# Four-layer graph neural network over 6250 nodes and 106250 edges

A Trainium2 kernel in raw Bass, and a series of changes to it. Each change is traced through the code, then its result is given.

The edges are cut into 880 steps of up to 128 edges, and each step belongs to one block of 128 destination nodes. For layers 1 to 3 the pool queue gathers source rows from `table` into 40 slots of `ring`, the vector engine compares node numbers with `dst_tab` to make one-hot matrices, the scalar engine weighs them in the first two of these sums, and the tensor engine multiplies them with the gathered rows into one of four PSUM banks. The vector engine's `add_sum` then adds each product to its block in `A`, over 22 turns of 40 slots. Counting semaphores such as `used`, `sum_added` and `hot_w` order the engines against each other. Within one engine, `Chain` increments a semaphore on an instruction and waits for that count before the next one.

## The inputs

The reference program's inputs, by name, type and shape:

~~~text
x: float32 [6250, 256]
src: int32 [106250]
dst: int32 [106250]
edge_weight: float32 [106250]
L0_gnn_weight: float32 [256, 256]
L0_gnn_bias: float32 [256]
L1_gnn_W: float32 [256, 256]
L1_gnn_b: float32 [256]
L1_gnn_mag_w: float32 [1, 256]
L1_gnn_mag_b: float32 [1]
L1_gnn_attn_w: float32 [1, 512]
L2_gnn_W: float32 [256, 256]
L2_gnn_a: float32 [1, 512]
L3_gnn_w_neigh: float32 [256, 256]
L3_gnn_w_self: float32 [256, 256]
L3_gnn_b_self: float32 [256]
~~~

## The kernel

This version passes the check below. Parts that the changes do not touch are left out, as marked.

~~~python
from contextlib import ExitStack
import concourse.bass as bass
from concourse import mybir
P = 128
F32 = mybir.dt.float32
BF16 = mybir.dt.bfloat16
I32 = mybir.dt.int32
ALU = mybir.AluOpType
ACT = mybir.ActivationFunctionType
AX = mybir.AxisListType
N, D, E = 6250, 256, 106250
NB = -(-N // P)
TAIL = N - (NB - 1) * P
ET = -(-E // P)
EC = -(-ET // P)
W = D + 3
AUX, AUX2, AUX3 = D, D + 1, D + 2
RING = 16
HALF = RING // 2
S_REAL = ET + NB - 1
ITERS = -(-S_REAL // RING)
S = ITERS * RING
assert S - S_REAL <= 1
SH = S // 2
UN = 7
IX_EACH = 2 * (ITERS + 1)
assert ITERS % 2 == 1
assert NB % UN == 0 and SH <= 512 and TAIL > 96
OUTER = NB // UN
ACC_BANKS = 4
SLOTS = 40
GR = 20
NG = S // GR
TURNS = S // SLOTS
BATCH = 5
HOTS = 10
CMP = 10
SUBS = GR // BATCH
OWN = 4
BIG = 2e30
CW = S + 4
assert S % SLOTS == 0 and SLOTS == 2 * GR
KEEP = 8
LAST = 64
assert NB <= LAST
FAR = 1 << 20
MIN_NORM, LN_EPS = 1e-15, 1e-5
CLIP = 0.99999988079071044921875
MAX_BALL = 1.0 - 1e-5
LAYERS = 4
def gnn_program(nc, x, src, dst, edge_weight, w0, bias0, w1, b1, mag_w, mag_b, attn_w, w2, a2,
                w_neigh, w_self, b_self, out):
    with ExitStack() as ctx:
        def sb(name, shape, dt=F32):
            return ctx.enter_context(nc.sbuf_tensor(name, shape, dt))
        sems = {}
        def sem(name):
            if name not in sems:
                sems[name] = ctx.enter_context(nc.semaphore(name))
            return sems[name]
        X = sb("X", [P, NB, D])
        H = sb("H", [P, NB, W])
        A = sb("A", [P, NB, W])
        G = sb("G", [P, RING, W])
# ... lines 65 to 109 left out
        table = nc.dram_tensor("table", [NB * P, W], F32, kind="Internal").ap()
        rows_dram = nc.dram_tensor("rows_dram", [S, P], BF16, kind="Internal").ap()
        cuts_dram = nc.dram_tensor("cuts_dram", [S, P + 1], BF16, kind="Internal").ap()
        links_dram = nc.dram_tensor("links_dram", [3, CW], BF16, kind="Internal").ap()
        own_dram = nc.dram_tensor("own_dram", [P, S], F32, kind="Internal").ap()
        x_dram = nc.dram_tensor("x_dram", [NB * P, D], F32, kind="Internal").ap()
        sums_dram = nc.dram_tensor("sums_dram", [NB, P, W], F32, kind="Internal").ap()
        psum = ctx.enter_context(nc.psum_tensor("psum", [P, 8, 512], F32))
        hot_bank = [psum[:, 6 + h, :].bitcast(BF16).rearrange("p (k e) -> p k e", k=HALF) for h in range(2)]
        iota_psum = psum[:, 6, P:2 * P]
        turned = [psum[:, k % 4, 0:D] for k in range(UN)]
        product = [psum[:, 4 + k % 4, 0:D] for k in range(UN)]
        ncol = {}
        def col(name):
            if name not in ncol:
                ncol[name] = len(ncol)
                assert len(ncol) <= 36
            return cols[:, ncol[name], :]
        def colb(name, b):
            c = col(name)
            return c[:, bass.ds(b, 1)]
        a_flat = A[:, :, :].rearrange("p b w -> p (b w)")
        h_flat = H[:, :, :].rearrange("p b w -> p (b w)")
# ... lines 133 to 138 left out
        RSW = NG * (P + 1)
# ... lines 140 to 207 left out
        FULL = (ET - 1) // P
        WHOLE = ET - 1 - FULL * P
        REST = E - (ET - 1) * P
        def block_of(eng, v):
            return nc.s_assert_within(eng.snap(v & (LAST - 1)), 0, NB - 1,
                                      skip_runtime_bounds_check_because="set-up clamps the steps' blocks to NB - 1")
        def blocks_at(engine, first, n):
            return nc.values_load_multi_w_load_instructions(
                block_tab[0:1, bass.ds(first, n)], engines=(engine,), min_val=0, max_val=NB - 1,
                skip_runtime_bounds_check_because="set-up clamps the steps' blocks to NB - 1")[1]
        block = ctx.enter_context(nc.Block())
        def sweep(eng, chain, step, then=None):
            with eng.Fori(0, OUTER) as i:
                for k in range(UN):
                    ins = step(i * UN + k, k)
                ins.then_inc(chain.sem, 1)
            chain.n += OUTER
            eng.wait_ge(chain.sem, chain.n)
        class Chain:
            def __init__(self, eng, name):
                self.eng, self.sem, self.n, self.turn, self.each = eng, sem(name), 0, None, 0
            def __call__(self, ins):
                ins.then_inc(self.sem, 1)
                self.n += 1
                self.eng.wait_ge(self.sem, self.n if self.turn is None else self.turn * self.each + self.n)
            def loop_begin(self, i, each):
                self.turn, self.each, self.first = i, each, self.n
            def loop_end(self, turns):
                assert self.n - self.first == self.each, self.n - self.first
                self.n = self.first + turns * self.each
                self.turn = None
        def landed(eng, i, shift, k):
            eng.wait_ge(sem(f"gathered{k + shift % (2 * RING)}"), i * 16 + 16 * (shift // (2 * RING) + 1))
        def batch_in(eng, q, i, j, ahead=0):
            eng.wait_ge(sem(f"batch_in{j}"), i * (16 * BATCH) + 16 * BATCH * (q * TURNS + 1 + ahead))
        def blk(t, b, lo=0, hi=D):
            return t[:, bass.ds(b, 1), lo:hi].rearrange("p b d -> p (b d)")
        @block.sync
        def _(sp):
            def rows_in(name, dram, t):
                sp.dma_start(t[:, 0:FULL, :], dram[0:FULL * P * P].rearrange("(c p e) -> p c e", c=FULL, p=P)).then_inc(sem("edges_in"), 16)
                sp.dma_start(t[0:WHOLE, FULL, :], dram[FULL * P * P:(ET - 1) * P].rearrange("(p e) -> p e", e=P)).then_inc(sem("edges_in"), 16)
                sp.dma_start(t[WHOLE:WHOLE + 1, FULL, 0:REST], dram[(ET - 1) * P:E].rearrange("(p e) -> p e", p=1)).then_inc(sem("edges_in"), 16)
# ... lines 251 to 264 left out
            sp.dma_start(bias_row["bs"], b_self.rearrange("(p d) -> p d", p=1)).then_inc(sem("weights_in"), 16)
            sp.dma_start(wide["bb"], bias0.rearrange("(p d) -> p d", p=1).to_broadcast([P, D])).then_inc(sem("weights_in"), 16)
            for name, row in (("mag", mag_w), ("at_s", attn_w[:, 0:D]), ("at_t", attn_w[:, D:2 * D])):
                sp.dma_start(wide[name], row.to_broadcast([P, D])).then_inc(sem("vectors_in"), 16)
            sp.dma_start(mag_b_col[:, :], mag_b.rearrange("(p d) -> p d", p=1).to_broadcast([P, 1])).then_inc(sem("weights_in"), 16)
            sp.wait_ge(sem("x_padded"), 1)
            sp.dma_start(X[:, 0:NB - 1, :], x[0:(NB - 1) * P, :].rearrange("(b p) d -> p b d", p=P)).then_inc(sem("x_in"), 16)
            sp.dma_start(X[0:TAIL, NB - 1, :], x[(NB - 1) * P:N, :]).then_inc(sem("x_in"), 16)
            def store_table(layer):
                sp.wait_ge(sem("rows_ready"), layer + 1)
                sp.dma_start(table.rearrange("(b p) w -> p b w", p=P), H[:, :, :]).then_inc(sem("table_stored"), 16)
            def steps_of(first):
                return nc.values_load_multi_w_load_instructions(
                    b_tab[0:1, bass.ds(first, RING)], engines=(mybir.EngineType.SP,), min_val=0, max_val=LAST + NB - 1)[1]
            def store_sum0(i, v, k):
                out_ = sums_dram[bass.ds(block_of(sp, v), 1)]
                sp.wait_ge(sem("added"), i * RING + (ACC_BANKS + k + 1))
                sp.sem_inc(sem("sp_go"), 1)
                sp.dma_start(out_.rearrange("o p w -> (o p) w"), running[:, k % KEEP, :],
                             cond=v >> 6).then_inc(sem(f"stored{k % KEEP}"), 16)
# ... lines 285 to 291 left out
            def sums_back(n):
                sp.dma_start(A[:, :, :], sums_dram.rearrange("b p w -> p b w")).then_inc(sem("sums_back"), 16)
# ... lines 294 to 301 left out
            def keep_x(q):
                sp.wait_ge(sem("x_ready"), q + 1)
                sp.dma_start(x_dram.rearrange("(b p) d -> p b d", p=P), X[:, :, :]).then_inc(sem("x_kept"), 16)
            def x_back(q):
                sp.wait_ge(sem("used"), SLOTS + (q + 1) * S)
                sp.dma_start(X[:, :, :], x_dram.rearrange("(b p) d -> p b d", p=P)).then_inc(sem("x_in"), 16)
# ... lines 308 to 317 left out
            if LAYERS > 1:
# ... lines 319 to 324 left out
                for name, row in (("a_src", a2[:, 0:D]), ("a_dst", a2[:, D:2 * D])):
                    sp.dma_start(wide[name], row.to_broadcast([P, D])).then_inc(sem("vectors_in"), 16)
                x_back(0)
            if LAYERS > 2:
# ... lines 329 to 340 left out
        def _(pool):
# ... lines 342 to 356 left out
            def gathers(q):
                pool.wait_ge(sem("x_kept"), 16 * (q + 1))
                for s in range(S):
                    if s % BATCH == 0:
                        pool.wait_ge(sem("used"), q * S + s + BATCH)
                    pool.indirect_dma_start(ring[:, s % SLOTS, :], None, table,
                                            bass.IndirectOffsetOnAxis(src_tab[:, s:s + 1], 0)
                                            ).then_inc(sem(f"batch_in{s // BATCH % (SLOTS // BATCH)}"), 16)
            def gathers_layer0():
                with pool.Fori(0, ITERS // 2) as i:
                    for g in range(2):
                        gather_group(i, 2 * RING, g * RING, g_of[g], g * RING)
                gather_group(0, 2 * RING, S - RING, G, 0)
# ... lines 370 to 393 left out
        def _(pe):
# ... lines 395 to 422 left out
            def transform(n, weight, bias=None):
                def turn(b, k, j):
                    pe.wait_ge(sem("staged"), j + 1)
                    pe.wait_ge(sem("turned_kept"), j + (UN - 2))
                    for c in range(2):
                        ins = pe.transpose(turned[k][:, c * P:c * P + P], staged[:, k, c * P:c * P + P], ident[:, :])
                    ins.then_inc(sem("turned"), 1)
# ... lines 430 to 444 left out
            def sum_step0(i, each, shift, slots, k):
                pe.wait_ge(sem("hot"), i * each + (shift + k + 1 + 2 * RING))
                pe.wait_ge(sem("added"), i * each + (shift + k + 1))
                landed(pe, i, shift, k)
                pe.matmul(psum[:, k % ACC_BANKS, 0:W], onehot[:, k, :], slots[:, k, :],
                          start=True, stop=True).then_inc(sem("slot_used"), 1)
            def sum_step(q, i, k):
                if q < 2:
                    pe.wait_ge(sem("hot_w"), i * SLOTS + (q * S + GR + k + 1))
                elif k % BATCH == 0:
                    pe.wait_ge(sem("hot_1"), i * (SLOTS // BATCH) + (k // BATCH + 1))
                    batch_in(pe, q, i, k // BATCH)
                pe.wait_ge(sem("sum_added"), i * SLOTS + (q * S + k + 1))
                pe.matmul(psum[:, k % ACC_BANKS, 0:W], hots[:, k % HOTS, :], ring[:, k, :],
                          start=True, stop=True).then_inc(sem("used"), 1)
            def turn_hots(i, shift, par):
                for h in range(2):
# ... lines 462 to 465 left out
                    ins.then_inc(sem("hot_turned"), 1)
            def own_blocks(first):
                vs = nc.values_load_multi_w_load_instructions(
                    b_tab[0:1, bass.ds(first, RING)], engines=(mybir.EngineType.PE,), min_val=0, max_val=LAST + NB - 1)[1]
                return [block_of(pe, v) for v in vs]
            def own_row(i, shift, bs, k):
                if k % HALF == 0:
                    pe.wait_ge(sem("hot_kept"), i * 4 + (shift // HALF + k // HALF + 3))
                pe.wait_ge(sem("own_used"), i * 2 * RING + (shift + k + 1))
                pe.matmul(psum[:, 4 + k % 2, 0:D + 1], oht[:, k, :], blk(H, bs[k], 0, D + 1),
                          start=True, stop=True).then_inc(sem("own_row"), 1)
            def sums_layer0():
                turn_hots(0, 0, 0)
                bs = own_blocks(0)
                for k in range(RING):
                    own_row(0, 0, bs, k)
                with pe.Fori(0, ITERS // 2) as i:
                    for g in range(2):
                        bs = own_blocks(i * 2 * RING + (g + 1) * RING)
                        turn_hots(i, (g + 1) * RING, 1 - g)
                        for k in range(RING):
                            own_row(i, (g + 1) * RING, bs, k)
                            sum_step0(i, 2 * RING, g * RING, g_of[g], k)
                for k in range(RING):
                    sum_step0(0, 2 * RING, S - RING, G, k)
            def own_batch(q, i, h, m, first):
                vs = blocks_at(mybir.EngineType.PE, i * SLOTS + first * BATCH, BATCH)
                if m == 0:
                    pe.wait_ge(sem("own_taken"), i * 2 + (first // SUBS + 1))
                pe.wait_ge(sem("hot_t"), i * (2 * SUBS) + (first + 3))
                for k in range(BATCH):
                    c = m * BATCH + k
                    ins = pe.matmul(psum[:, 4 + h, c * OWN:c * OWN + P], hot_t[:, first % 2, k, :],
                                    u_parts[:, bass.ds(vs[k] * OWN, P)], start=True, stop=True)
                ins.then_inc(sem("own_done"), 1)
            def turn_scores(n):
                pe.wait_ge(sem("scores"), n)
                pe.transpose(psum[0:GR, 4, 0:P], cand, ident[:, :]).then_inc(sem("scores_t"), 1)
            def turn_ends(n):
                pe.wait_ge(sem("ends"), n)
                pe.sem_inc(sem("pe_go"), 1)
                pe.transpose(psum[0:1, 5, 0:GR], run_max[:, P - 1:P], ident[0:GR, 0:GR])
                pe.transpose(psum[0:1, 5, GR:2 * GR], back_max[:, 0:1], ident[0:GR, 0:GR]).then_inc(sem("ends_t"), 1)
            def turn_links(n):
                pe.wait_ge(sem("links"), n)
                pe.sem_inc(sem("pe_go"), 1)
                pe.transpose(psum[0:GR, 6, 0:1], link_in, ident[0:1, 0:1])
                pe.transpose(psum[0:GR, 6, 1:2], link_out, ident[0:1, 0:1]).then_inc(sem("links_t"), 1)
            def turn_maxima(n):
                pe.wait_ge(sem("maxima"), n)
                pe.sem_inc(sem("pe_go"), 1)
                pe.transpose(psum[:, 7, 0:GR], run_max, ident[0:GR, 0:GR]).then_inc(sem("maxima_t"), 1)
            def spread_fade(n):
                pe.wait_ge(sem("fade"), n)
                pe.sem_inc(sem("pe_go"), 1)
                pe.matmul(psum[:, 7, P:P + 1], ones0, fade, start=True, stop=True).then_inc(sem("fade_t"), 1)
            def softmax_sums():
                pe.wait_ge(sem("links_in"), 16 * 5)
                pe.wait_ge(sem("ones0"), 1)
                pe.matmul(psum[:, 7, 2 * P:2 * P + NG], ones0, dst_tab[0:1, 0:S:GR],
                          start=True, stop=True).then_inc(sem("first_dst"), 1)
                turn_scores(1)
                turn_ends(1)
                turn_links(1)
                turn_maxima(1)
                spread_fade(1)
                def turn(i, last):
                    for h in range(2):
                        on = not (last and h)
                        n = i * 2 + (h + 2)
                        for k in range(GR):
                            sum_step(0, i, h * GR + k)
                            if on and k == 8:
                                turn_scores(n)
                            if on and k == 10:
                                turn_ends(n)
                            if on and k == 12:
                                turn_links(n)
                            if on and k == 14:
                                turn_maxima(n)
                        if on:
                            spread_fade(n)
                for i in range(TURNS):
                    turn(i, i == TURNS - 1)
            def scored_sums():
                pe.wait_ge(sem("u_parts"), 1)
                for m in range(SUBS):
                    own_batch(1, 0, 0, m, m)
                def turn(i, last):
                    for h in range(2):
                        for k in range(GR):
                            sum_step(1, i, h * GR + k)
                            if not (last and h) and k in (4, 8, 12, 15):
                                m = (4, 8, 12, 15).index(k)
                                own_batch(1, i, 1 - h, m, SUBS + h * SUBS + m)
                for i in range(TURNS):
                    turn(i, i == TURNS - 1)
            def plain_sums():
                for i in range(TURNS):
                    for k in range(SLOTS):
                        sum_step(2, i, k)
            sums_layer0()
            transform(0, wT["w0T"])
            if LAYERS > 1:
                transform(1, wT["w1T"], bias_row["b1"])
                softmax_sums()
            if LAYERS > 2:
                transform(2, wT["w2T"])
# ... lines 574 to 579 left out
        def _(act):
            chain = Chain(act, "act_step")
            def func(out_, in_, f, **kw):
                kw.setdefault("bias", zero_col[:, 0:1])
                return act.activation(out_, in_, f, **kw)
# ... lines 585 to 588 left out
            def keep_turned(n):
                with act.Fori(0, OUTER) as i:
                    for k in range(UN):
                        act.wait_ge(sem("turned"), i * UN + (n * NB + k + 1))
                        act.wait_ge(sem("product_kept"), i * UN + (n * NB + k + 1))
                        act.copy(vT[:, k, :], turned[k]).then_inc(sem("turned_kept"), 1)
            def indices(i, each, shift, half, ix0=0):
                act.wait_ge(sem("slot_used"), i * each + (shift + half * HALF + HALF))
                act.copy(ix[:, ix0 + half * HALF:ix0 + half * HALF + HALF],
                         src_tab[:, bass.ds(i * each + (shift + half * HALF), HALF)]).then_inc(sem("ix_ready"), 1)
            def weigh0(i, each, shift, k, par=0):
                act.wait_ge(sem("slot_used"), i * each + (shift + k + 1 + RING))
                func(onehot[:, k, :], plain_of[par][:, k, :], ACT.Identity,
                     scale=coef[:, k:k + 1]).then_inc(sem("hot"), 1)
# ... lines 603 to 608 left out
            def weigh(q, i, t):
                if t % CMP == 0:
                    act.wait_ge(sem("equal_in"), i * (SLOTS // CMP) + (q * (S // CMP) + t // CMP + 1))
                act.wait_ge(sem("used"), i * SLOTS + (SLOTS + q * S + t + 1 - HOTS))
                func(hots[:, t % HOTS, :], equal[:, t % GR, :], ACT.Identity,
                     scale=cg[t // GR][:, t % GR:t % GR + 1]).then_inc(sem("hot_w"), 1)
            def dst_rows_in(i, first):
                act.wait_ge(sem("hot_t"), i * (2 * SUBS) + (first + 1))
                act.sem_inc(sem("act_go"), 1)
                m = first % 2
                act.dma_start(dst_rows[:, m, :, :],
                              rows_dram[bass.ds(i * SLOTS + first * BATCH, BATCH), :].rearrange("(o k) e -> o k e", o=1)
                              .to_broadcast([P, BATCH, P])).then_inc(sem(f"dst_rows{m}"), 16)
            def weighted(q):
                if q == 1:
# ... lines 624 to 626 left out
                group_coefs(q, 0, 0)
                def turn(i, last):
                    for h in range(2):
                        for k in range(GR):
                            if q == 1 and k in (0, 3, 7, 11) and not (last and h):
                                dst_rows_in(i, SUBS + h * SUBS + (0, 3, 7, 11).index(k))
                            weigh(q, i, h * GR + k)
                        if not (last and h):
                            group_coefs(q, i, h + 1)
                for i in range(TURNS):
                    turn(i, i == TURNS - 1)
            def rstd(n):
                act.wait_ge(sem("var_ready"), n + 1)
                func(col("std"), mv[:, :, 1], ACT.Sqrt, bias=tiny[:, 0:1]).then_inc(sem("std_ready"), 1)
# ... lines 641 to 665 left out
            def keep_hots(i, shift):
                for h in range(2):
                    act.wait_ge(sem("hot_turned"), i * 4 + (shift // HALF + h + 1))
                    act.wait_ge(sem("own_row"), i * 2 * RING + (shift + h * HALF + HALF))
                    act.copy(oht[:, h * HALF:h * HALF + HALF, :], hot_bank[h]).then_inc(sem("hot_kept"), 1)
            def edge_roots(n):
                act.wait_ge(sem("sn2"), n)
                func(ec[10], ec[9], ACT.Sqrt).then_inc(sem("sn"), 1)
            def edge_logs(n):
                act.wait_ge(sem("sn_clipped"), n)
                func(ec[14], ec[13], ACT.Ln, bias=tiny[:, 1:2])
                func(ec[15], ec[13], ACT.Ln, bias=tiny[:, 1:2], scale=-1.0).then_inc(sem("logs"), 1)
            def group_layer0(i, g, last=False):
                n = i * 2 + (g + 1)
                edge_roots(n)
# ... lines 681 to 698 left out
            group_layer0(0, ITERS - 1, True)
            def node_func(n, out_, in_, f, **kw):
                act.wait_ge(sem("arg_ready"), n)
                func(out_, in_, f, **kw).then_inc(sem("value_ready"), 1)
            def node_logs(n, c):
                act.wait_ge(sem("arg_ready"), n)
                func(col("ln_p"), col(c), ACT.Ln, bias=tiny[:, 1:2])
                func(col("ln_m"), col(c), ACT.Ln, bias=tiny[:, 1:2], scale=-1.0).then_inc(sem("value_ready"), 1)
# ... lines 707 to 758 left out
        def _(dve):
# ... lines 760 to 809 left out
            for h in range(2):
# ... lines 811 to 816 left out
                chain(stt(dst_tab[:, a:z], iota_s[:, a:z], -float(P), psum[:, h, 0:SH], ALU.mult, ALU.add))
                chain(tt(own_out[:, a:z], own_out[:, a:z], psum[:, h, 0:SH], ALU.is_equal))
            dve.memset(same_tab[:, 0:1], 0.0)
            chain(tt(same_tab[:, 1:S], iota_s[:, 1:S], iota_s[:, 0:S - 1], ALU.is_equal))
            chain(ts(iota_s[0:1, :], iota_s[0:1, :], float(NB - 1), None, ALU.min))
            dve.tensor_copy(block_tab, iota_s[0:1, :])
            chain(ts(b_tab[:, S - 1:S], iota_s[0:1, S - 1:S], 0.0, None, ALU.add))
            chain(ts(iota_s[0:1, :], iota_s[0:1, :], float(LAST), None, ALU.add))
            chain(stt(b_tab[:, 0:S - 1], same_tab[0:1, 1:S], -float(LAST), iota_s[0:1, 0:S - 1], ALU.mult, ALU.add))
            if S > S_REAL:
                chain(dve.memset(same_tab[:, S_REAL:S], 1.0))
            dve.sem_inc(sem("tables_kept"), 1)
            chain(ts(own_out, own_out, -1.0, BIG, ALU.add, ALU.mult))
            dve.wait_ge(sem("dst_turned"), 1)
            for c in range(EC):
                n = min(P, S - c * P)
                ins = dve.tensor_copy(turned_dst[0:n, c, :], psum[0:n, c // 4, c % 4 * P:c % 4 * P + P])
            for h in range(2):
                a, z = h * SH, h * SH + SH
                ins = tt(row_b[:, a:z], row_a[:, a:z], dst_tab[0:1, a:z], ALU.subtract)
# ... lines 837 to 862 left out
                chain(tt(col("t2"), m0, m1, ALU.subtract))
                ts(mv[:, :, 0], col("t0"), 0.5, None, ALU.mult)
                chain(stt(col("t2"), col("t2"), 0.25, col("t2"), ALU.mult, ALU.mult))
                chain(stt(mv[:, :, 1], col("t1"), 1.0 / D, col("t2"), ALU.mult, ALU.add))
                dve.sem_inc(sem("var_ready"), 1)
                dve.wait_ge(sem("std_ready"), n + 1)
                chain(dve.reciprocal(col("rstd"), col("std")))
                stt(col("nmr"), mv[:, :, 0], -1.0, col("rstd"), ALU.mult, ALU.mult).then_inc(sem("rstd_ready"), 1)
                dve.wait_ge(sem("h_ready"), OUTER * (n + 1))
            def compare(out_, first, n, numbers=None):
                numbers = iota_node[:, :] if numbers is None else numbers
                return tt(out_, numbers.rearrange("p (o n) -> p o n", o=1).to_broadcast([P, n, P]),
                          dst_tab[:, bass.ds(first, n)].rearrange("p (s o) -> p s o", o=1).to_broadcast([P, n, P]),
                          ALU.is_equal)
            def add_sum0(i, each, shift, k):
                dve.wait_ge(sem("slot_used"), i * each + (2 * RING + shift + k + 1))
                dve.wait_ge(sem(f"stored{k % KEEP}"), i * (each // KEEP * 16) + ((shift + k) // KEEP * 16 + 16))
                dve.wait_ge(sem("added"), i * each + (ACC_BANKS + shift + k))
                stt(running[:, k % KEEP, :], running[:, (k - 1) % KEEP, :], same_tab[:, bass.ds(i * each + (shift + k), 1)],
                    psum[:, k % ACC_BANKS, 0:W], ALU.mult, ALU.add).then_inc(sem("added"), 1)
            def add_sum(q, i, t, at, same=None):
                dve.wait_ge(sem("sum_added"), i * SLOTS + (ACC_BANKS + q * S + t))
                dve.wait_ge(sem("used"), i * SLOTS + (SLOTS + q * S + t + 1))
                if same is None:
                    same = same_tab[:, bass.ds(i * SLOTS + t, 1)]
                total = blk(A, at, 0, W)
                stt(total, total, same, psum[:, t % ACC_BANKS, 0:W], ALU.mult, ALU.add).then_inc(sem("sum_added"), 1)
            def equals(q, i, t):
                dve.wait_ge(sem("hot_w"), i * SLOTS + (q * S + t + CMP))
                compare(equal[:, t % GR:t % GR + CMP, :], i * SLOTS + t, CMP, iota_psum).then_inc(sem("equal_in"), 1)
            def ring_in(q, i, h):
                for j in range(SUBS):
                    batch_in(dve, q, i, h % 2 * SUBS + j, h // 2)
            def guard(out_, in_, least=MIN_NORM ** 2):
                chain(ts(out_, in_, least, None, ALU.max))
            calls = [0]
            def scalar_func(ins):
                ins.then_inc(sem("arg_ready"), 1)
                calls[0] += 1
                dve.wait_ge(sem("value_ready"), calls[0])
            sq = [0, 0]
            def ask_squares():
                dve.sem_inc(sem("sq_go"), 1)
            def got_squares():
                sq[1] += 1
                dve.wait_ge(sem("sq_done"), sq[1])
            def rows(source, k_scale, b):
                return ts(blk(source, b), blk(source, b), colb(k_scale, b), None, ALU.mult)
# ... lines 911 to 917 left out
            def plain_hots(i, shift, par):
                for h in range(2):
                    dve.wait_ge(sem("hot"), i * 2 * RING + (shift + h * HALF + HALF))
                    compare(plain_of[par][:, h * HALF:h * HALF + HALF, :], i * 2 * RING + (shift + h * HALF),
                            HALF).then_inc(sem("plain_hot"), 1)
            def own_dot(i, shift, par, k):
# ... lines 924 to 928 left out
                stt(junk0[:, k % 2, :], own[:, 0:D], 1.0, g_of[par][:, k, 0:D], ALU.mult, ALU.mult,
                    accum_out=ec[1][:, k:k + 1]).then_inc(sem("own_used"), 1)
            def edge_numbers(i, g, par, last=False):
                n = i * 2 + (g + 1)
                dve.wait_ge(sem("own_used"), i * 2 * RING + (2 + (g + 1) * RING))
# ... lines 934 to 1025 left out
            def keep_products(n, step):
                with dve.Fori(0, OUTER) as i:
                    for k in range(UN):
                        dve.wait_ge(sem("product"), i * UN + (n * NB + k + 1))
                        step(i * UN + k, k).then_inc(sem("product_kept"), 1)
                dve.wait_ge(sem("product_kept"), UN + (n + 1) * NB)
# ... lines 1032 to 1043 left out
            def artanh_of_norm():
                scalar_func(ts(col("f1"), col("f0"), CLIP, None, ALU.min))
                chain(tt(col("t3"), col("ln_p"), col("ln_m"), ALU.subtract))
                chain(ts(col("t3"), col("t3"), 0.5, None, ALU.mult))
# ... lines 1048 to 1085 left out
            def best_scores(i, h):
                ring_in(0, i, h)
                at = ring[:, h % 2 * GR:h % 2 * GR + GR, :]
                chain(tt(tg, at[:, :, AUX3], not_own[:, bass.ds(i * SLOTS + h * GR, GR)], ALU.add))
                tt(cand, tg, at[:, :, AUX2], ALU.max).then_inc(sem("scores"), 1)
# ... lines 1091 to 1096 left out
            def row_links(i, h):
# ... lines 1098 to 1104 left out
                tt(link_in, run_row[:, 0:GR], no_link[:, bass.ds(s0, GR)], ALU.add)
                tt(link_out, back_row[:, 1:GR + 1], no_link[:, bass.ds(s0 + 1, GR)], ALU.add).then_inc(sem("links"), 1)
                dve.wait_ge(sem("links"), i * 2 + (h + 1))
                chain(tt(peak, link_in[:, 0:1], back_row[:, 0:1], ALU.max))
# ... lines 1109 to 1115 left out
            def softmax_exponents(i, h):
                dve.wait_ge(sem("maxima_t"), i * 2 + (h + 1))
                dve.wait_ge(sem("coef_ready"), i * 2 + (h + 1))
                tt(zg[h % 2], ring[:, h % 2 * GR:h % 2 * GR + GR, AUX2], psum[:, 7, 0:GR],
                   ALU.subtract).then_inc(sem("z_ready"), 1)
            def fade_first(i, h):
                dve.wait_ge(sem("fade_t"), i * 2 + (h + 1))
                chain(stt(fade_1, psum[:, 7, P:P + 1], -1.0, is_first[:, bass.ds(i * 2 + h, 1)], ALU.add, ALU.mult))
                chain(ts(same_g[:, h:h + 1], fade_1, 1.0, same_tab[:, bass.ds(i * SLOTS + h * GR, 1)], ALU.add, ALU.mult))
            def softmax_sums():
                chain(dve.tensor_copy(iota_psum, iota_node[:, :]))
                dve.wait_ge(sem("links_in"), 16 * 5)
                equals(0, 0, 0)
                equals(0, 0, CMP)
                best_scores(0, 0)
                row_maxima(0, 0)
                row_links(0, 0)
                group_maxima(0, 0)
                softmax_exponents(0, 0)
                def turn(i, last):
                    for h in range(2):
                        at = blocks_at(mybir.EngineType.DVE, i * SLOTS + h * GR, GR)
                        fade_first(i, h)
                        for k in range(GR):
                            add_sum(0, i, h * GR + k, at[k], same_g[:, h:h + 1] if k == 0 else None)
                            if last and h:
                                continue
                            if k == 3:
                                equals(0, i, (h + 1) * GR)
                            if k == 6:
                                best_scores(i, h + 1)
                            if k == 8:
                                row_maxima(i, h + 1)
                            if k == 10:
                                row_links(i, h + 1)
                            if k == 12:
                                group_maxima(i, h + 1)
                            if k == 14:
                                softmax_exponents(i, h + 1)
                            if k == 17:
                                equals(0, i, (h + 1) * GR + CMP)
                for i in range(TURNS):
                    turn(i, i == TURNS - 1)
            def split_u():
# ... lines 1160 to 1166 left out
                dve.sem_inc(sem("u_parts"), 1)
            def turned_hots(i, first):
                dve.wait_ge(sem(f"dst_rows{first % 2}"), i * (16 * SUBS) + 16 * (first // 2 + 1))
                dve.wait_ge(sem("own_done"), i * (2 * SUBS) + (first + 1))
                ts(hot_t[:, first % 2, :, :].rearrange("p k e -> p (k e)"),
                   dst_rows[:, first % 2, :, :].rearrange("p k e -> p (k e)"), iota_part[:, 0:1], None,
                   ALU.is_equal).then_inc(sem("hot_t"), 1)
            def leaky_exponents(i, h):
                ring_in(1, i, h)
                dve.wait_ge(sem("own_done"), i * (2 * SUBS) + (2 + SUBS * (h + 1)))
                dve.tensor_reduce(tg, psum[:, 4 + h % 2, 0:GR * OWN].rearrange("p (k c) -> p k c", c=OWN)[:, :, 0:3], AX.X,
                                  ALU.add).then_inc(sem("own_taken"), 1)
                dve.wait_ge(sem("own_taken"), i * 2 + (h + 3))
                chain(tt(tg, tg, ring[:, h % 2 * GR:h % 2 * GR + GR, AUX2], ALU.add))
                chain(ts(cand, tg, -0.2, None, ALU.mult))
                dve.wait_ge(sem("coef_ready"), i * 2 + (NG + h + 1))
                stt(zg[h % 2], tg, -1.0, cand, ALU.mult, ALU.min).then_inc(sem("z_ready"), 1)
            def scored_sums():
                chain(dve.tensor_copy(iota_psum, iota_node[:, :]))
                for first in range(SUBS):
                    turned_hots(0, first)
                equals(1, 0, 0)
                equals(1, 0, CMP)
                leaky_exponents(0, 0)
                def turn(i, last):
                    for h in range(2):
                        at = blocks_at(mybir.EngineType.DVE, i * SLOTS + h * GR, GR)
                        for k in range(GR):
                            add_sum(1, i, h * GR + k, at[k])
                            if last and h:
                                continue
                            if k in (0, 4, 8, 12):
                                turned_hots(i, SUBS + h * SUBS + k // 4)
                            if k == 2:
                                equals(1, i, (h + 1) * GR)
                            if k == 15:
                                leaky_exponents(i, h + 1)
                            if k == 17:
                                equals(1, i, (h + 1) * GR + CMP)
                for i in range(TURNS):
                    turn(i, i == TURNS - 1)
            def plain_sums():
                def ones(i, j):
                    dve.wait_ge(sem("used"), i * SLOTS + (SLOTS + 2 * S + (j - 1) * BATCH))
                    compare(hots[:, j % 2 * BATCH:j % 2 * BATCH + BATCH, :], i * SLOTS + j * BATCH,
                            BATCH, iota_psum).then_inc(sem("hot_1"), 1)
                chain(dve.tensor_copy(iota_psum, iota_node[:, :]))
                ones(0, 0)
                def turn(i, last):
                    for t in range(SLOTS):
                        if t % GR == 0:
                            at = blocks_at(mybir.EngineType.DVE, i * SLOTS + t, GR)
                        if t % BATCH == 0 and not (last and t == SLOTS - BATCH):
                            ones(i, t // BATCH + 1)
                        add_sum(2, i, t, at[t % GR])
                for i in range(TURNS):
                    turn(i, i == TURNS - 1)
            if LAYERS > 1:
                dve.sem_inc(sem("x_ready"), 1)
# ... lines 1226 to 1240 left out
                dve.tensor_copy(H[:, :, AUX2], col("ss"))
                chain(ts(H[:, :, AUX3], col("st"), -1.0, -1e9, ALU.mult, ALU.add))
                dve.sem_inc(sem("rows_ready"), 1)
                dve.memset(ones0, 1.0).then_inc(sem("ones0"), 1)
                dve.memset(run_row[:, GR:GR + 1], 0.0)
                chain(dve.memset(back_row[:, GR:GR + 1], -BIG))
                dve.wait_ge(sem("first_dst"), 1)
                chain(ts(is_first, psum[:, 7, 2 * P:2 * P + NG], iota_part[:, 0:1], None, ALU.is_equal))
                softmax_sums()
                dve.wait_ge(sem("sum_added"), ACC_BANKS + S)
            if LAYERS > 1:
                chain(ts(col("t0"), A[:, :, AUX], 1e-10, None, ALU.add))
                chain(dve.reciprocal(col("t0"), col("t0")))
                sweep(dve, chain, lambda b, k: stt(blk(A, b), blk(A, b), colb("t0", b), blk(H, b), ALU.mult, ALU.add))
                ask_squares()
                got_squares()
                scalar_func(ts(col("f0"), col("aa"), MIN_NORM ** 2, None, ALU.max))
                scalar_func(ts(col("t0"), col("f0"), 1.0, None, ALU.mult))
                chain(dve.reciprocal(col("t1"), col("f0")))
# ... lines 1260 to 1270 left out
            if LAYERS > 2:
# ... lines 1272 to 1274 left out
                keep_products(2, lambda b, k: dve.tensor_copy(blk(H, b), product[k]))
                dve.wait_ge(sem("vectors_in"), 16 * 5)
                dots(H, lambda b: wide["a_src"], "u")
                dots(H, lambda b: wide["a_dst"], "st")
                split_u()
                dve.memset(H[:, :, AUX], 1.0)
                chain(dve.tensor_copy(H[:, :, AUX2], col("st")))
                dve.sem_inc(sem("rows_ready"), 1)
                scored_sums()
                dve.wait_ge(sem("sum_added"), ACC_BANKS + 2 * S)
                chain(ts(tiny[:, 7:8], iota_part[:, :], float(TAIL), None, ALU.is_ge))
                chain(tt(A[:, NB - 1, AUX:AUX + 1], A[:, NB - 1, AUX:AUX + 1], tiny[:, 7:8], ALU.add))
                chain(dve.reciprocal(col("t0"), A[:, :, AUX]))
                sweep(dve, chain, lambda b, k: rows(A, "t0", b))
                sweep(dve, chain, lambda b, k: ts(blk(H, b), blk(A, b), 0.0, None, ALU.min))
                dve.sem_inc(sem("elu_min"), 1)
                dve.wait_ge(sem("x_in"), 96)
                sweep(dve, chain, lambda b, k: stt(blk(X, b), blk(A, b), 0.0, blk(X, b), ALU.max, ALU.add))
                dve.wait_ge(sem("elu_exp"), OUTER)
                sweep(dve, chain, lambda b, k: stt(blk(X, b), blk(H, b), -1.0, blk(X, b), ALU.add, ALU.add))
            if LAYERS > 3:
                dve.sem_inc(sem("x_ready"), 1)
                layernorm(3)
                chain(dve.memset(H[:, :, AUX:W], 1.0))
                dve.sem_inc(sem("rows_ready"), 1)
                dve.wait_ge(sem("table_stored"), 64)
                dve.sem_inc(sem("v_ready"), 1)
                keep_products(3, lambda b, k: dve.tensor_copy(blk(H, b), product[k]))
                plain_sums()
                dve.wait_ge(sem("sum_added"), ACC_BANKS + 3 * S)
                chain(ts(col("t0"), A[:, :, AUX], 1.0, None, ALU.max))
                chain(dve.reciprocal(col("t0"), col("t0")))
                sweep(dve, chain, lambda b, k: rows(A, "t0", b))
                dve.sem_inc(sem("v_ready"), 1)
                keep_products(4, lambda b, k: tt(blk(H, b), blk(H, b), product[k], ALU.add))
                dve.wait_ge(sem("x_in"), 112)
                sweep(dve, chain, lambda b, k: tt(blk(X, b), blk(X, b), blk(H, b), ALU.add))
            dve.sem_inc(sem("x_final"), 1)
_INS = ["x", "src", "dst", "edge_weight", "L0_gnn_weight", "L0_gnn_bias", "L1_gnn_W", "L1_gnn_b", "L1_gnn_mag_w",
        "L1_gnn_mag_b", "L1_gnn_attn_w", "L2_gnn_W", "L2_gnn_a", "L3_gnn_w_neigh", "L3_gnn_w_self", "L3_gnn_b_self"]
def kernel(**inputs):
    import numpy as _np
    import concourse.bacc as _bacc
    from concourse.bass_utils import run_bass_kernel_spmd as _run
    nc = _bacc.Bacc("TRN2", target_bir_lowering=False, num_devices=1, dynamic_dma_scratch_size=6144)
    arrays, args = {}, []
    for name in _INS:
        a = _np.ascontiguousarray(inputs[name])
        arrays[f"in_{name}"] = a
        args.append(nc.dram_tensor(f"in_{name}", a.shape, mybir.dt.from_np(a.dtype), kind="ExternalInput").ap())
    args.append(nc.dram_tensor("out_0", (N, D), F32, kind="ExternalOutput").ap())
# ... lines 1326 to 1328 left out
~~~

## The check

Each version is built for the chip and then run in the instruction-level simulator with its race detector on. The run must end, and the outputs must be finite and agree with the reference within bounds. A version can fail by a data race (a PSUM bank conflict among them), a semaphore race, a deadlock, NaN or inf, wrong values, a read of memory that it has not written, or a refusal by the build. The simulator fills memory that was never written with NaN and refuses most reads of bytes that still belong to an earlier tile.

## Change 1, to the kernel above

~~~diff
--- before.py
+++ after.py
@@ -116,7 +116,6 @@
         sums_dram = nc.dram_tensor("sums_dram", [NB, P, W], F32, kind="Internal").ap()
         psum = ctx.enter_context(nc.psum_tensor("psum", [P, 8, 512], F32))
         hot_bank = [psum[:, 6 + h, :].bitcast(BF16).rearrange("p (k e) -> p k e", k=HALF) for h in range(2)]
-        iota_psum = psum[:, 6, P:2 * P]
         turned = [psum[:, k % 4, 0:D] for k in range(UN)]
         product = [psum[:, 4 + k % 4, 0:D] for k in range(UN)]
         ncol = {}
@@ -869,9 +868,8 @@
                 chain(dve.reciprocal(col("rstd"), col("std")))
                 stt(col("nmr"), mv[:, :, 0], -1.0, col("rstd"), ALU.mult, ALU.mult).then_inc(sem("rstd_ready"), 1)
                 dve.wait_ge(sem("h_ready"), OUTER * (n + 1))
-            def compare(out_, first, n, numbers=None):
-                numbers = iota_node[:, :] if numbers is None else numbers
-                return tt(out_, numbers.rearrange("p (o n) -> p o n", o=1).to_broadcast([P, n, P]),
+            def compare(out_, first, n):
+                return tt(out_, iota_node[:, :].rearrange("p (o n) -> p o n", o=1).to_broadcast([P, n, P]),
                           dst_tab[:, bass.ds(first, n)].rearrange("p (s o) -> p s o", o=1).to_broadcast([P, n, P]),
                           ALU.is_equal)
             def add_sum0(i, each, shift, k):
@@ -889,7 +887,7 @@
                 stt(total, total, same, psum[:, t % ACC_BANKS, 0:W], ALU.mult, ALU.add).then_inc(sem("sum_added"), 1)
             def equals(q, i, t):
                 dve.wait_ge(sem("hot_w"), i * SLOTS + (q * S + t + CMP))
-                compare(equal[:, t % GR:t % GR + CMP, :], i * SLOTS + t, CMP, iota_psum).then_inc(sem("equal_in"), 1)
+                compare(equal[:, t % GR:t % GR + CMP, :], i * SLOTS + t, CMP).then_inc(sem("equal_in"), 1)
             def ring_in(q, i, h):
                 for j in range(SUBS):
                     batch_in(dve, q, i, h % 2 * SUBS + j, h // 2)
@@ -1123,7 +1121,6 @@
                 chain(stt(fade_1, psum[:, 7, P:P + 1], -1.0, is_first[:, bass.ds(i * 2 + h, 1)], ALU.add, ALU.mult))
                 chain(ts(same_g[:, h:h + 1], fade_1, 1.0, same_tab[:, bass.ds(i * SLOTS + h * GR, 1)], ALU.add, ALU.mult))
             def softmax_sums():
-                chain(dve.tensor_copy(iota_psum, iota_node[:, :]))
                 dve.wait_ge(sem("links_in"), 16 * 5)
                 equals(0, 0, 0)
                 equals(0, 0, CMP)
@@ -1182,7 +1179,6 @@
                 dve.wait_ge(sem("coef_ready"), i * 2 + (NG + h + 1))
                 stt(zg[h % 2], tg, -1.0, cand, ALU.mult, ALU.min).then_inc(sem("z_ready"), 1)
             def scored_sums():
-                chain(dve.tensor_copy(iota_psum, iota_node[:, :]))
                 for first in range(SUBS):
                     turned_hots(0, first)
                 equals(1, 0, 0)
@@ -1209,8 +1205,7 @@
                 def ones(i, j):
                     dve.wait_ge(sem("used"), i * SLOTS + (SLOTS + 2 * S + (j - 1) * BATCH))
                     compare(hots[:, j % 2 * BATCH:j % 2 * BATCH + BATCH, :], i * SLOTS + j * BATCH,
-                            BATCH, iota_psum).then_inc(sem("hot_1"), 1)
-                chain(dve.tensor_copy(iota_psum, iota_node[:, :]))
+                            BATCH).then_inc(sem("hot_1"), 1)
                 ones(0, 0)
                 def turn(i, last):
                     for t in range(SLOTS):
@@ -1281,7 +1276,6 @@
                 chain(dve.tensor_copy(H[:, :, AUX2], col("st")))
                 dve.sem_inc(sem("rows_ready"), 1)
                 scored_sums()
-                dve.wait_ge(sem("sum_added"), ACC_BANKS + 2 * S)
                 chain(ts(tiny[:, 7:8], iota_part[:, :], float(TAIL), None, ALU.is_ge))
                 chain(tt(A[:, NB - 1, AUX:AUX + 1], A[:, NB - 1, AUX:AUX + 1], tiny[:, 7:8], ALU.add))
                 chain(dve.reciprocal(col("t0"), A[:, :, AUX]))
~~~

The change drops the PSUM copy iota_psum, so that compare always reads iota_node from SBUF, and removes the wait on sum_added that followed scored_sums. Two things are to be checked: whether iota_node holds the node numbers at every compare made by equals and ones, and whether the last add_sum of scored_sums has written A before the tt on A[:, NB - 1, AUX:AUX + 1] reads it.

In the kernel before the change, `chain(dve.tensor_copy(iota_psum, iota_node[:, :]))` opens `softmax_sums`, `scored_sums` and `plain_sums`. It therefore takes the node numbers out of `iota_node` three times, the last time after the first two sums are over. In `plain_sums` the vector engine's `ones` writes `hots` and its `add_sum` writes `A`. Layer 0's `plain_hots` already calls `compare` without `numbers`, on the same operands `iota_node` and `dst_tab`, which both start at partition 0. Every compare gets the same numbers as before.

The last `add_sum` of `scored_sums` writes 259 columns of one block of `A`, column 256 (`AUX`) among them. The next vector instruction is `chain(ts(tiny[:, 7:8], iota_part[:, :], float(TAIL), None, ALU.is_ge))`, which reads `iota_part` and writes `tiny`. `chain` waits for its completion before the `tt` is issued. The queue is strict FIFO, and the Trainium skill's page "VectorE: DVE Perf Modes" states that one intervening Vector op removes a same-engine stale read. The `tt` reads finished sums.

Verdict: it passes the check.

Result: the version passed the check.

## Change 2, on top of change 1

~~~diff
--- before.py
+++ after.py
@@ -1276,6 +1276,7 @@
                 chain(dve.tensor_copy(H[:, :, AUX2], col("st")))
                 dve.sem_inc(sem("rows_ready"), 1)
                 scored_sums()
+                dve.wait_ge(sem("sum_added"), ACC_BANKS + 2 * S)
                 chain(ts(tiny[:, 7:8], iota_part[:, :], float(TAIL), None, ALU.is_ge))
                 chain(tt(A[:, NB - 1, AUX:AUX + 1], A[:, NB - 1, AUX:AUX + 1], tiny[:, 7:8], ALU.add))
                 chain(dve.reciprocal(col("t0"), A[:, :, AUX]))
@@ -1295,7 +1296,6 @@
                 dve.sem_inc(sem("v_ready"), 1)
                 keep_products(3, lambda b, k: dve.tensor_copy(blk(H, b), product[k]))
                 plain_sums()
-                dve.wait_ge(sem("sum_added"), ACC_BANKS + 3 * S)
                 chain(ts(col("t0"), A[:, :, AUX], 1.0, None, ALU.max))
                 chain(dve.reciprocal(col("t0"), col("t0")))
                 sweep(dve, chain, lambda b, k: rows(A, "t0", b))
~~~

The change puts back the wait on sum_added after scored_sums and removes the one after plain_sums. Two things are to be checked: whether sum_added reaches ACC_BANKS + 2 * S exactly when the last add_sum of scored_sums completes, and whether the last add_sum of plain_sums has written A before the ts into col("t0") reads A[:, :, AUX].

Each `add_sum` waits for `i * SLOTS + (ACC_BANKS + q * S + t)` and adds 1 on completion, and 22 turns of 40 slots make 880 increments per sum. In `scored_sums` the last one, with q = 1, i = 21 and t = 39, waits for 4 + 880 + 879 = 1763 and raises `sum_added` to 1764. That is `ACC_BANKS + 2 * S`, so the restored wait passes exactly when that write is complete.

In `plain_sums` the last `add_sum` waits for 2643 and raises the count to 2644. At t = 39 neither `t % GR` nor `t % BATCH` is 0, so it is the last vector instruction of the sum. The next is the `ts` of `chain(ts(col("t0"), A[:, :, AUX], 1.0, None, ALU.max))`. The wait of `chain` comes after that `ts`, and no line waits for 2644 before it. The `add_sum` writes columns 0 to 258 of its block, and the `ts` reads column 256 of all 49 blocks. The Trainium skill's page "VectorE: DVE Perf Modes" states that the pipeline drain does not make such a read safe. The read of `A` races with the write.

Verdict: it fails with a data race.

Result: the version failed with a data race.

~~~text
RaceCondition: Single-core race (core 0)
READ(A) without proper synchronization with prior op WRITE(A) which is DVE instruction #9548, but this READ is only synchronized with DVE instructions through #9547.
Prior Instruction I-74578 : DVE TensorScalarPtr out=[dt.float32@A_set:R[DVE_tmp_74576][[12691, 128], [1, 259]]] in=[dt.float32@A_set:R[DVE_tmp_74576][[12691, 128], [1, 259]], dt.float32@same_tab_set+879:[[880, 128], [1, 1]], dt.float32@psum_set+1536:[[4096, 128], [1, 259]]] op0=AluOpType.mult reverse0=False op1=AluOpType.add reverse1=False apply_transpose=False is_tensor_scalar_addr=False is_scalar_tensor_tensor=True is_tensor_tensor_scan=False negate_second_output=False  update:S[sum_added]++1
[cut]
~~~

## Change 3, to the kernel above

~~~diff
--- before.py
+++ after.py
@@ -1182,7 +1182,6 @@
                 dve.wait_ge(sem("coef_ready"), i * 2 + (NG + h + 1))
                 stt(zg[h % 2], tg, -1.0, cand, ALU.mult, ALU.min).then_inc(sem("z_ready"), 1)
             def scored_sums():
-                chain(dve.tensor_copy(iota_psum, iota_node[:, :]))
                 for first in range(SUBS):
                     turned_hots(0, first)
                 equals(1, 0, 0)
~~~

The change removes the copy of iota_node into iota_psum at the start of scored_sums. Two things are to be checked: whether psum[:, 6, P:2 * P] holds the node numbers when equals(1, 0, 0) and the later equals calls read it, and whether turned_hots, now first in scored_sums, is ordered by its own waits on dst_rows and own_done.

`iota_psum` is columns 128 to 255 of PSUM bank 6. `product` is `psum[:, 4 + k % 4, 0:D]`, so k = 2 and k = 6 use columns 0 to 255 of the same bank. `transform(2, wT["w2T"])` runs between the two sums, and `keep_products(2, lambda b, k: dve.tensor_copy(blk(H, b), product[k]))` takes all 49 blocks before `scored_sums` starts. The last product in bank 6 is block 48, from i = 6 and k = 6.

`equals(1, 0, 0)` therefore compares destination numbers with features of block 48. On the 106 partitions with real nodes these are sums of 256 real products, not node numbers, so `equal` is 0 and `weigh` leaves 0 in `hots`. A destination whose edges all lie there gets 0 in column `AUX`, because `same` is 0 at its block's first step. `dve.reciprocal(col("t0"), A[:, :, AUX])` then makes infinity.

`turned_hots` reads `dst_rows` and `iota_part`. Its waits on `dst_rows` and `own_done` ask for 16 and 1 at `first` = 0, and for 32 and 3 at `first` = 2, so its order holds without the copy.

Verdict: it produces NaN or inf.

Result: the version produced NaN or inf.

~~~text
NonfiniteError: cols has 128 nonfinite elements, 100%
~~~

## Change 4, on top of change 1

~~~diff
--- before.py
+++ after.py
@@ -822,8 +822,6 @@
             chain(ts(b_tab[:, S - 1:S], iota_s[0:1, S - 1:S], 0.0, None, ALU.add))
             chain(ts(iota_s[0:1, :], iota_s[0:1, :], float(LAST), None, ALU.add))
             chain(stt(b_tab[:, 0:S - 1], same_tab[0:1, 1:S], -float(LAST), iota_s[0:1, 0:S - 1], ALU.mult, ALU.add))
-            if S > S_REAL:
-                chain(dve.memset(same_tab[:, S_REAL:S], 1.0))
             dve.sem_inc(sem("tables_kept"), 1)
             chain(ts(own_out, own_out, -1.0, BIG, ALU.add, ALU.mult))
             dve.wait_ge(sem("dst_turned"), 1)
@@ -1276,6 +1274,7 @@
                 chain(dve.tensor_copy(H[:, :, AUX2], col("st")))
                 dve.sem_inc(sem("rows_ready"), 1)
                 scored_sums()
+                dve.wait_ge(sem("sum_added"), ACC_BANKS + 2 * S)
                 chain(ts(tiny[:, 7:8], iota_part[:, :], float(TAIL), None, ALU.is_ge))
                 chain(tt(A[:, NB - 1, AUX:AUX + 1], A[:, NB - 1, AUX:AUX + 1], tiny[:, 7:8], ALU.add))
                 chain(dve.reciprocal(col("t0"), A[:, :, AUX]))
~~~

The change removes the memset that sets same_tab to 1 for the padding step and puts back the wait on sum_added after scored_sums. Two things are to be checked: whether same_tab[:, S_REAL:S] makes add_sum keep the total of the block to which the padding step is clamped, and whether every table write has completed when tables_kept is incremented.

`same_tab[:, 1:S]` is made by comparing neighbouring entries of `iota_s` before `ALU.min` clamps them to `NB - 1` = 48. S is 880 and S_REAL is 879, so step 879 is padding. Its unclamped number is above 48 and differs from the 48 of step 878, so its `same_tab` entry is 0, while `block_tab` sends it to block 48. `dst_tab` subtracts at least 49 * 128 = 6272 there, so an edge's destination of at most 6249 turns negative and matches no node.

The last `add_sum` thus computes `total` times 0 plus an empty product, and block 48 loses its sums. Layer 1 stays finite, since `ts` adds 1e-10 to `A[:, :, AUX]`. In layer 2, `tiny[:, 7:8]` adds 1 only from partition `TAIL` = 106 upward. Rows 0 to 105 of block 48 stay 0, and `dve.reciprocal(col("t0"), A[:, :, AUX])` makes them infinite.

Before `tables_kept`, the last table write is now the `stt` into `b_tab`. Its `chain` waits for completion, and the earlier copy into `block_tab` precedes it in the FIFO queue, so that place holds.

Verdict: it produces NaN or inf.

Result: the version produced NaN or inf.

~~~text
NonfiniteError: cols has 106 nonfinite elements, 82.8125%
~~~

## Change 5, on top of change 1

~~~diff
--- before.py
+++ after.py
@@ -1242,7 +1242,6 @@
                 dve.wait_ge(sem("first_dst"), 1)
                 chain(ts(is_first, psum[:, 7, 2 * P:2 * P + NG], iota_part[:, 0:1], None, ALU.is_equal))
                 softmax_sums()
-                dve.wait_ge(sem("sum_added"), ACC_BANKS + S)
             if LAYERS > 1:
                 chain(ts(col("t0"), A[:, :, AUX], 1e-10, None, ALU.add))
                 chain(dve.reciprocal(col("t0"), col("t0")))
@@ -1276,6 +1275,7 @@
                 chain(dve.tensor_copy(H[:, :, AUX2], col("st")))
                 dve.sem_inc(sem("rows_ready"), 1)
                 scored_sums()
+                dve.wait_ge(sem("sum_added"), ACC_BANKS + 2 * S)
                 chain(ts(tiny[:, 7:8], iota_part[:, :], float(TAIL), None, ALU.is_ge))
                 chain(tt(A[:, NB - 1, AUX:AUX + 1], A[:, NB - 1, AUX:AUX + 1], tiny[:, 7:8], ALU.add))
                 chain(dve.reciprocal(col("t0"), A[:, :, AUX]))
~~~

The change removes the wait on sum_added after softmax_sums and puts back the one after scored_sums. Two things are to be checked: whether sum_added reaches ACC_BANKS + 2 * S exactly when the last add_sum of scored_sums completes, and whether the last add_sum of softmax_sums has written A before the ts into col("t0") reads A[:, :, AUX].

`scored_sums` runs with q = 1, where an `add_sum` waits for `i * SLOTS + (ACC_BANKS + q * S + t)`. For i = 21 and t = 39 that is 840 + 4 + 880 + 39 = 1763, and its completion makes 1764. The restored wait asks for `ACC_BANKS + 2 * S` = 4 + 1760 = 1764, so it passes when the last `add_sum` is complete, and this place holds.

`softmax_sums` comes earlier, with q = 0. In its last turn, at h = 1, `if last and h:` skips everything after `add_sum`, so the one for slot 39 is the last vector instruction of the sum. It waits for 883, which covers the steps before it, and raises `sum_added` to 884 on completion. The next vector instruction is the `ts` of `chain(ts(col("t0"), A[:, :, AUX], 1e-10, None, ALU.add))`, and `chain` waits only after it. No line waits for 884 before it. The `add_sum` writes `blk(A, at, 0, W)`, column 256 included, and the `ts` reads that column of all 49 blocks. The Trainium skill's page "VectorE: DVE Perf Modes" denies that the drain between two Vector ops makes a result visible, so the read of `A` races with the write.

Verdict: it fails with a data race.

Result: the version failed with a data race.

~~~text
RaceCondition: Single-core race (core 0)
READ(A) without proper synchronization with prior op WRITE(A) which is DVE instruction #6541, but this READ is only synchronized with DVE instructions through #6540.
Prior Instruction I-52028 : DVE TensorScalarPtr out=[dt.float32@A_set:R[DVE_tmp_52026][[12691, 128], [1, 259]]] in=[dt.float32@A_set:R[DVE_tmp_52026][[12691, 128], [1, 259]], dt.float32@same_tab_set+879:[[880, 128], [1, 1]], dt.float32@psum_set+1536:[[4096, 128], [1, 259]]] op0=AluOpType.mult reverse0=False op1=AluOpType.add reverse1=False apply_transpose=False is_tensor_scalar_addr=False is_scalar_tensor_tensor=True is_tensor_tensor_scan=False negate_second_output=False  update:S[sum_added]++1
[cut]
~~~

## Change 6, to the kernel above

~~~diff
--- before.py
+++ after.py
@@ -1123,7 +1123,6 @@
                 chain(stt(fade_1, psum[:, 7, P:P + 1], -1.0, is_first[:, bass.ds(i * 2 + h, 1)], ALU.add, ALU.mult))
                 chain(ts(same_g[:, h:h + 1], fade_1, 1.0, same_tab[:, bass.ds(i * SLOTS + h * GR, 1)], ALU.add, ALU.mult))
             def softmax_sums():
-                chain(dve.tensor_copy(iota_psum, iota_node[:, :]))
                 dve.wait_ge(sem("links_in"), 16 * 5)
                 equals(0, 0, 0)
                 equals(0, 0, CMP)
~~~

The change removes the copy of iota_node into iota_psum at the start of softmax_sums. Two things are to be checked: whether scored_sums and plain_sums each fill iota_psum before their own compares read it, and whether psum[:, 6, P:2 * P] holds the node numbers when equals(0, 0, 0) and the later equals calls of softmax_sums read it.

`scored_sums` and `plain_sums` still open with `chain(dve.tensor_copy(iota_psum, iota_node[:, :]))` before `equals(1, 0, 0)` and `ones(0, 0)`, and `chain` waits for that copy. In these sums `sum_step` writes banks 0 to 3 and `own_batch` banks 4 and 5, so bank 6 keeps the numbers. This place holds.

For `softmax_sums` the tensor engine first runs `transform(1, wT["w1T"], bias_row["b1"])`. `product` is `psum[:, 4 + k % 4, 0:D]`, so k = 2 and k = 6 land in bank 6, columns 0 to 255, over `iota_psum`, which is columns 128 to 255. The vector engine enters after `dve.wait_ge(sem("first_dst"), 1)`, set by a matmul behind all of `transform(1)`, and matmuls complete in program order.

`equals(0, 0, 0)` thus compares destinations with features of block 48, the last one at k = 6. On the 106 partitions with real nodes nothing matches, and `hots` gets zeros. A destination fed only by those partitions has 0 in `A` and in column `AUX`. `ts` adds 1e-10, so the reciprocal is finite and the `sweep` yields 0 plus `H`. The neighbours' contribution is lost, and the values are wrong.

Verdict: it gives wrong values.

Result: the version gave wrong values.

~~~text
output 0 (6250, 256): relative error 2.238e-01 (under 2e-2 is asked for); farthest at (2949, 179): -1.5588901042938232 for 0.4415614604949951
~~~
